# A change to a kernel

A Trainium2 kernel in raw Bass. Each change is traced through the code before it is run; then its result is given, and at the end why.

## The inputs

From the reference program:

~~~python
kernel_name = 'mk_vit_tower_cls_d1_tok_img768_r4_64a31e'
~~~

The reference program's inputs, by name, type and shape:

~~~text
x: float32 [4, 3, 512, 192]
cls_tok: float32 [1, 1, 192]
L0_tok_freq_bands: float32 [6]
L0_tok_W: float32 [192, 6912]
L0_attn_Wq: float32 [192, 64]
L0_attn_Wk: float32 [192, 64]
L0_attn_Wv: float32 [192, 192]
L0_attn_Wf: float32 [192, 64]
L0_attn_bf: float32 [64]
L0_attn_Wo: float32 [192, 192]
L0_attn_gamma: float32 [192]
L0_attn_beta: float32 [192]
L0_ffn_router_w: float32 [192, 8]
L0_ffn_w_gate: float32 [8, 192, 192]
L0_ffn_w_up: float32 [8, 192, 192]
L0_ffn_w_down: float32 [8, 192, 192]
L0_ffn_ws_gate: float32 [192, 768]
L0_ffn_ws_up: float32 [192, 768]
L0_ffn_ws_down: float32 [768, 192]
L0_ffn_sg_w: float32 [192, 1]
L0_ffn_sg_b: float32 [1]
~~~

## The kernel

This version passes the check below. Parts that the changes do not touch are left out, as marked.

~~~python
from contextlib import ExitStack
import numpy as np
import concourse.bass as bass
from concourse import mybir
F32 = mybir.dt.float32
F32R = mybir.dt.float32r
BF16 = mybir.dt.bfloat16
I32 = mybir.dt.int32
ALU = mybir.AluOpType
ACT = mybir.ActivationFunctionType
AX_X = mybir.AxisListType.X
P = 128
B = 4
C3 = 3
T = 512
D = 192
DB = D - P
NF = 6
M = 64
NE = 8
HS = 768
NCS = HS // P
NT = T // P
J = C3 * D
JC = J // P
NG = 2 * JC + 1
SLOTS = 3
CLS = 2
NR = NE + 2
# ... lines 30 to 36 stand in the diff
C_DEST, C_GATE = XD, XD + 1
GROUPS = (1, 2, 4, 5, 5, 5, 7, 5, 5)
# ... lines 39 to 47 left out
TWO_PI = float(np.float32(2.0 * np.pi))
# ... lines 49 to 51 left out
MAX_ODDS = float(np.float32(1e6) - np.float32(1.0))
CLIP = 20.0
# ... lines 54 to 64 stand in the diff
                     ("rank", NE), ("o_a", D), ("o_b", D), ("dest", 2 * NBLK), ("iota", NTILE)):
    PACK[name_] = (sum(n for _, n in PACK.values()), cols_)
PACKED = sum(n for _, n in PACK.values())
def build(nc, xT, wT, freqs, cls_tok, packed, wsa, wsb, wds, wea, web, wdea, wdeb, blank, slots, ydram, out):
    with ExitStack() as ctx:
        def sb(name, shape, dt=F32):
            return ctx.enter_context(nc.sbuf_tensor(name, shape, dt))
        def sem(name):
            return ctx.enter_context(nc.semaphore(name))
        with ExitStack() as first:
            w_tok = first.enter_context(nc.sbuf_tensor("w_tok", [P, NG, 2 * 3, D], F32))
            feat = first.enter_context(nc.sbuf_tensor("feat", [P, SLOTS, 6, T], F32))
# ... lines 77 to 104 left out
        f_col = sb("f_col", [P, NF + 3])
# ... lines 106 to 113 left out
        H = sb("H", [P, B, NT, D])
# ... lines 115 to 119 left out
        with nc.sbuf_tensor("r", [P, 7, T], F32) as r:
# ... lines 121 to 132 left out
        h_c = sb("h_c", [CLS, 1, D])
# ... lines 134 to 144 left out
        oh1, oh2 = sb("oh1", [P, NT + 1, NE]), sb("oh2", [P, NT + 1, NE])
        oh12 = sb("oh12", [P, NT + 1, NE], BF16)
# ... lines 147 to 157 left out
        posf = sb("posf", [P, NT + 1, 2])
        posi = sb("posi", [P, 2, NT + 1, 2], I32)
        em_z, em_r, em_w = sb("em_z", [1, NTILE, NE - 1]), sb("em_r", [1, NTILE]), sb("em_w", [1, NTILE])
        emap, emapi = sb("emap", [1, NTILE]), sb("emapi", [1, NTILE], I32)
        ps = ctx.enter_context(nc.psum_tensor("ps", [P, 8, 512], F32))
        R_E, R_PHI, R_S, R_P, R_C, R_QK, R_K = range(7)
# ... lines 164 to 195 stand in the diff
        yscat = [sem(f"yscat{i}") for i in range(NYR)]
        y_in = [sem(f"y_in{b}") for b in range(B)]
        def width(a):
            cls = a == 0
            return (CLS, CLS, 1) if cls else (T, P, NT)
# ... lines 201 to 218 left out
        def ranked(a):
            return NT + 1 if a == 1 else NT
# ... lines 221 to 243 left out
        def _(sp):
            def load_x(b, k):
                sem_ = xc_in[k]
                if k < JC:
                    sp.dma_start(x[:, k, :], xT[b, k * P:(k + 1) * P, :]).then_inc(sem_, 16)
                else:
                    for half in range(2):
                        sp.dma_start(x[half * DB:(half + 1) * DB, k, :], xT[b, JC * P:J, :]).then_inc(sem_, 16)
            def load_wt(k):
                if k < 2 * JC:
                    j0 = (k // 2) * P
                    src = wT[j0:j0 + P, :, :].rearrange("j (c q i) o -> j c q (i o)", c=2, q=2)[:, :, k % 2, :]
                    sp.dma_start(w_tok[:, k, :, :].rearrange("p (c i) o -> p c (i o)", c=2), src).then_inc(wt_in[k], 16)
                else:
# ... lines 258 to 269 stand in the diff
                if k % 2 == 0:
                    load_x(0, x_block(k))
                load_wt(k)
            sp.dma_start(raw_sa[:, :], wsa).then_inc(ws_in, 16)
            sp.dma_start(raw_sb[:, :], wsb).then_inc(ws_in, 16)
            def next_x(a):
                for k in range(JC + 1):
                    sp.wait_ge(r_ready, NG * a + min(2 * k + 2, NG))
                    load_x(a + 1, k)
            next_x(0)
            sp.dma_start(slots, blank).then_inc(blank_in, 16)
            sp.dma_start(w_down[:, :, :].rearrange("p c d -> p (c d)"), wds).then_inc(wds_in, 16)
            next_x(1)
            next_x(2)
            sp.wait_ge(tok_group, NG * B)
            for p in range(EP):
                cut = slice(p * NE // EP, (p + 1) * NE // EP)
                cols = slice(cut.start * 2 * D, cut.stop * 2 * D)
                sp.dma_start(raw_a[:, cut, :].rearrange("p e n -> p (e n)"), wea[:, cols]).then_inc(eraw_in, 16)
                sp.dma_start(raw_b[:, cut, :].rearrange("p e n -> p (e n)"), web[:, cols]).then_inc(eraw_in, 16)
            sp.wait_ge(esplit_done, EP)
            sp.dma_start(wd_ea[:, :, :].rearrange("p e d -> p (e d)"), wdea).then_inc(wde_in, 16)
            sp.dma_start(wd_eb[:, :, :].rearrange("p e d -> p (e d)"), wdeb).then_inc(wde_in, 16)
            sp.wait_ge(scat, scattered(B))
            s = 0
            for g, n in enumerate(GROUPS):
                if s >= NXS:
                    last = s + n - 1 - NXS
                    for i in range(NYR):
                        sp.wait_ge(yscat[i], 16 * (last // NYR + 1))
# ... lines 300 to 302 left out
            for i in range(NYR):
                sp.wait_ge(yscat[i], 16 * len(range(i, NTILE, NYR)))
# ... lines 305 to 309 left out
            for c in range(2):
                lo = c * NTOK + B * T
                sp.dma_start(y_cls[:, c, :], ydram[lo:lo + CLS, :]).then_inc(yc_in, 16)
            def store(b):
                sp.wait_ge(final_ready, b + 1)
                sp.dma_start(out[b, 1:T + 1, :].rearrange("(i p) d -> p i d", p=P), H[:, b, :, :]).then_inc(out_dma, 16)
            for b in range(B - 1):
                store(b)
# ... lines 318 to 325 stand in the diff
            def rounds(a, k):
                q = NG * a + k
                if not (q < SLOTS):
                    pool.wait_ge(tok_group, q - SLOTS + 1)
                if a == 0 and k == 0:
                    pool.wait_ge(f_in, 32)
                pool.wait_ge(xc_in[x_block(k)], x_parts(k) * (a + 1))
                for i in range(3):
# ... lines 334 to 339 stand in the diff
                if a >= 2:
                    pool.wait_ge(scat, scattered(a - 1))
                for a_ in ((0, 1) if a == 1 else (a,)):
                    TP, nt = width(a_)[1:]
                    b0 = NBLK - 1 if a_ == 0 else (a_ - 1) * NT
# ... lines 345 to 349 left out
            def scatter(a, t):
                if t == 0:
                    pool.wait_ge(blank_in, 16)
                    pool.wait_ge(payb_ready, a)
                    pool.wait_ge(gates_ready, a + 1)
                    pool.wait_ge(slots_ready, a)
# ... lines 356 to 378 left out
            for t in range(ranked(B)):
                scatter(B, t)
            for s in range(NTILE):
                y_scatter(s)
        @block.scalar
# ... lines 384 to 389 stand in the diff
                                   scale=TWO_PI).then_inc(sin_ready, 1)
                if 1 in halves:
                    act.activation(feat[:, k % SLOTS, 3:6, :], feat[:, k % SLOTS, 3:6, :], ACT.Sin,
                                   bias=half_pi[:, :], scale=-TWO_PI).then_inc(sin_ready, 1)
            def take_h(b):
                act.wait_ge(tok_group, NG * (b + 1))
# ... lines 396 to 401 left out
            def attn1(a):
                W, TP, nt = width(a)
                act.wait_ge(xpose1, a + 1)
                act.activation(xt_a[:, 0:W], ps[:, A0, 0:W], ACT.Copy).then_inc(xta_ready, 1)
# ... lines 406 to 416 left out
            def odds(a):
                W, TP, nt = width(a)
                act.wait_ge(f_psum, a + 1)
                act.activation(r[:, R_S, 0:W], ps[:, A0, 0:W], ACT.Exp, bias=neg_bf[:, :],
                               scale=-1.0).then_inc(odds_ready, 1)
                act.wait_ge(e_ready, a + 1)
                act.activation(r[:, R_E, 0:W], r[:, R_E, 0:W], ACT.Exp).then_inc(ee_ready, 1)
            def log_odds(a):
                W, TP, nt = width(a)
                act.wait_ge(oddsc_ready, a + 1)
                act.activation(r[:, R_S, 0:W], r[:, R_S, 0:W], ACT.Ln, bias=one[:, :], scale=1.0).then_inc(s_ready, 1)
# ... lines 428 to 443 left out
            def attn3(a):
                act.wait_ge(at_diag, a + 1)
                for j in range(NT - 1):
                    bank, c0 = score_place(j)
                    ins = act.activation(at[:, j, P:T - P * j], ps[:, bank, c0 + P:c0 + T - P * j], ACT.Copy)
                ins.then_inc(at_rest, 1)
            def attn6(a):
                W, TP, nt = width(a)
                act.wait_ge(xpose2, a + 1)
                act.activation(xt_a[:, 0:W], ps[:, A0, 0:W], ACT.Identity, bias=gb_a[:, 1:2],
                               scale=gb_a[:, 0:1]).then_inc(nta_ready, 1)
# ... lines 455 to 462 left out
            def router(a):
                W, TP, nt = width(a)
                act.wait_ge(dz_ready, a + 1)
                act.activation(ez[0:TP, 0:nt, :], dz[0:TP, 0:nt, :], ACT.Exp).then_inc(ez_ready, 1)
            def take_ranks(a):
                bank, c0 = rank_place(a)
                n = ranked(a) + 1
                act.wait_ge(rank_psum, a)
                act.activation(rks[:, 0:n, :].rearrange("p t e -> p (t e)"), ps[:, bank, c0:c0 + n * NE],
                               ACT.Copy).then_inc(rk_ready, 1)
            def silu(q):
                act.wait_ge(g_psum, q + 1)
                if q >= 2:
                    act.wait_ge(hid_ready, q - 1)
                act.activation(s_ring[:, q % 2, :], ps[:, shared_bank(q, 0), :], ACT.Silu).then_inc(silu_ready, 1)
# ... lines 478 to 484 left out
            def expert_hi(p):
                act.wait_ge(eraw_in, 32 * EP)
                cut = slice(p * NE // EP, (p + 1) * NE // EP)
                act.activation(e_hi[:, cut, :].rearrange("p e n -> p (e n)"),
                               raw_a[:, cut, :].rearrange("p e n -> p (e n)"), ACT.Copy)
                act.activation(e_b[:, cut, :].rearrange("p e n -> p (e n)"),
                               raw_b[:, cut, :].rearrange("p e n -> p (e n)"), ACT.Copy).then_inc(esplit_hi, 1)
            def tile_high(s):
# ... lines 493 to 495 left out
                act.activation(xhr[:, s % 2, :], ps[:, XT[s % 2], 0:2 * P], ACT.Copy).then_inc(rxh_ready, 1)
            def tile_silu(s):
                act.wait_ge(rgu_psum, s + 1)
                if s >= 2:
                    act.wait_ge(rhid_ready, s - 1)
                act.activation(sr[:, s % 2, :], ps[:, GU[s % 2], 0:D], ACT.Silu).then_inc(rsilu_ready, 1)
            def tile_hidden_t(s):
# ... lines 503 to 505 left out
                act.activation(htr[:, s % 2, :], ps[:, HT, 0:2 * P], ACT.Copy).then_inc(rhtr_ready, 1)
            def cls_silu(n):
# ... lines 508 to 513 stand in the diff
            sines(0, 1)
            sines(0, 2)
            attn1(0)
            sines(0, 3)
# ... lines 518 to 525 left out
            sines(0, 7)
            attn8(0)
            sines(0, 8)
            sines(1, 0)
            router(0)
# ... lines 531 to 540 stand in the diff
                sines(b, 4)
                take_v(b, 1)
# ... lines 543 to 549 left out
                sines(b, 6)
                sines(b, 7)
                attn6(b)
                sines(b, 8)
                attn8(b)
# ... lines 555 to 564 stand in the diff
                    take_v(B, 0)
                if q == Q_V23:
# ... lines 567 to 574 left out
                if q == Q_X2:
                    attn6(B)
                if q == Q_X3:
                    attn8(B)
                if q == Q_LG:
# ... lines 580 to 587 stand in the diff
                if 1 <= i < NTILE + 1:
# ... lines 589 to 591 left out
            silu(NQB)
# ... lines 593 to 597 left out
        def _(dve):
# ... lines 599 to 629 left out
            def remainders(a, k):
                q = NG * a + k
                s = k % SLOTS
                dve.wait_ge(n_ready, q + 1)
                for i in range(3):
                    fi = f_index(k, i)
# ... lines 636 to 644 stand in the diff
                    dve.wait_ge(cls_in, 16)
                elif 0 in parts:
                    dve.wait_ge(h_ready, a)
                layernorm(residual(a), normed(a), a, 0, TP, nt, xn_ready, parts=parts)
            def attn1(a):
                W, TP, nt = width(a)
                dve.wait_ge(xpose1, a + 1)
                dve.tensor_copy(xt_b[:, 0:W], ps[0:DB, A1, 0:W]).then_inc(xtb_ready, 1)
# ... lines 653 to 656 left out
            def clip_odds(a):
# ... lines 658 to 661 left out
                dve.scalar_tensor_tensor(r[:, R_PHI, 0:W], ps[:, A2, 0:W], 0.0, r[:, R_E, 0:W],
                                         ALU.max, ALU.add).then_inc(phi_ready, 1)
            def running_sum(a):
                W, TP, nt = width(a)
                dve.wait_ge(s_ready, a + 1)
                dve.tensor_tensor_scan(r[:, R_C, 0:W], one[:, 0:1].to_broadcast([P, W]), r[:, R_S, 0:W],
                                       0.0 if a == 0 else s_c[:, 0:1], ALU.mult, ALU.add).then_inc(scan_ready, 1)
# ... lines 669 to 672 left out
            def weigh_qk(a):
# ... lines 674 to 676 left out
                dve.scalar_tensor_tensor(r[:, R_QK, 0:W], r[:, R_PHI, 0:W], qk_scale[:, 0:1], r[:, R_P, 0:W],
                                         ALU.mult, ALU.mult).then_inc(qk_ready, 1)
# ... lines 679 to 683 left out
            def attn3(a):
                W, TP, nt = width(a)
                dve.wait_ge(at_psum, a + 1)
                for j in range(nt):
                    bank, c0 = score_place(j)
# ... lines 689 to 695 left out
            def divide(a):
                W, TP, nt = width(a)
                xn_ = normed(a)
                n = min(2, nt)
                dve.wait_ge(av_psum, a + 1)
                for i in range((nt + 1) // 2):
                    ins = dve.tensor_scalar(den[0:TP, 2 * i:2 * i + n], ps[0:TP, AV_BANK[i], 0:n * (D + 1)].rearrange(
                        "p (t d) -> p t d", d=D + 1)[:, :, D], DEN_EPS, None, ALU.add)
                ins.then_inc(den_ready, 1)
                dve.wait_ge(den_ready, a + 1)
                dve.reciprocal(rden[0:TP, 0:nt], den[0:TP, 0:nt]).then_inc(rden_ready, 1)
                dve.wait_ge(rden_ready, a + 1)
                for i in range(nt):
                    c0 = (i % 2) * (D + 1)
                    ins = dve.tensor_scalar(xn_[0:TP, i, 0:D], ps[0:TP, AV_BANK[i // 2], c0:c0 + D],
                                            rden[0:TP, i:i + 1], None, ALU.mult)
                ins.then_inc(hh_ready, 1)
                dve.wait_ge(hh_ready, a + 1)
            def norm_heads(a, parts=(0, 1, 2)):
                W, TP, nt = width(a)
                layernorm(normed(a), normed(a), a, 1, TP, nt, hn_ready, parts=parts)
            def attn5(a):
                divide(a)
                norm_heads(a)
# ... lines 720 to 724 left out
            def attn7(a, parts=(0, 1, 2)):
                W, TP, nt = width(a)
                h_ = residual(a)
                dve.wait_ge(wo_psum, a + 1)
                n = min(2, nt)
                for i in range((nt + 1) // 2):
                    ins = dve.tensor_tensor(
                        h_[0:TP, 2 * i:2 * i + n, :], h_[0:TP, 2 * i:2 * i + n, :],
                        ps[0:TP, WO_BANK[i], 0:n * D].rearrange("p (t d) -> p t d", d=D), ALU.add)
                ins.then_inc(h2_ready, 1)
                dve.wait_ge(h2_ready, a + 1)
                norm_rest(a, parts)
            def norm_rest(a, parts):
                W, TP, nt = width(a)
                if a >= 3 and 0 in parts:
                    dve.wait_ge(scat, scattered(a - 2))
                layernorm(residual(a), payload(a), a, 2, TP, nt, xn2_ready, twice=True, parts=parts)
            def attn8(a):
# ... lines 743 to 746 left out
                dve.tensor_tensor(xl_b_, ps[:, A1, 0:W], xh_b_.bitcast(F32), ALU.subtract).then_inc(xl_ready, 1)
            def router(a):
                W, TP, nt = width(a)
                step = [0]
                def next_(ins):
                    step[0] += 1
                    ins.then_inc(top_step, 1)
                    dve.wait_ge(top_step, TOPS * a + step[0])
# ... lines 755 to 758 left out
                dve.wait_ge(lg_psum, a + 1)
                next_(dve.tensor_copy(lg[0:TP, 0:nt, :], ps[0:TP, logit_bank(a), 0:16 * nt].rearrange(
                    "p (t n) -> p t n", n=16)[:, :, 0:NE + 1]))
                for row, (src, oh) in enumerate(zip((L, L2), choice(a))):
                    best, at_ = top[0:TP, 2 * row, 0:nt], top[0:TP, 2 * row + 1, 0:nt]
                    next_(dve.tensor_reduce(best, src, AX_X, ALU.max))
                    next_(dve.tensor_tensor(K, src, wide(best), ALU.is_equal))
                    next_(dve.tensor_tensor(K, K, ranks, ALU.mult))
                    next_(dve.tensor_reduce(at_, K, AX_X, ALU.max))
                    next_(dve.tensor_tensor(oh, K, wide(at_), ALU.is_equal))
# ... lines 769 to 774 stand in the diff
            def gates(a):
                W, TP, nt = width(a)
                step = [0]
                def next_(ins):
                    step[0] += 1
                    ins.then_inc(gt_step, 1)
                    dve.wait_ge(gt_step, GSTEPS * a + step[0])
                dve.wait_ge(ez_ready, a + 1)
                e, iz_ = ez[0:TP, 0:nt, :], iz[0:TP, 0:nt, :]
                om_, p2_ = om[0:TP, 0:nt], p2[0:TP, 0:nt]
# ... lines 785 to 793 stand in the diff
                    dve.wait_ge(scat, scattered(a - 1))
                dve.tensor_tensor(payload(a)[:, :, C_GATE], iz_[:, :, 0], om_, ALU.mult)
                dve.tensor_tensor(payload(a, 1)[:, :, C_GATE], p2_, om_, ALU.mult).then_inc(gates_ready, 1)
                assert step[0] == GSTEPS
            def places(a, parts=(0, 1, 2)):
                n = ranked(a)
                step = [(0, 9, 15)[parts[0]]]
                def next_(ins):
                    step[0] += 1
                    ins.then_inc(pos_step, 1)
                    dve.wait_ge(pos_step, PSTEPS * (a - 1) + step[0])
# ... lines 805 to 807 left out
                if 0 in parts:
                    dve.wait_ge(rk_ready, a)
# ... lines 810 to 821 left out
                if 1 in parts:
# ... lines 823 to 833 left out
                    ins.then_inc(slots_ready, 1)
# ... lines 835 to 849 left out
            def hidden(q):
                dve.wait_ge(u_psum, q + 1)
                dve.wait_ge(silu_ready, q + 1)
                if q >= 3:
                    dve.wait_ge(down_ready, q - 2)
                dve.tensor_tensor(hid_ring[:, q % 3, :], s_ring[:, q % 2, :], ps[:, shared_bank(q, 1), :],
                                  ALU.mult).then_inc(hid_ready, 1)
            def finish(f):
                dve.wait_ge(down_ready, NCS * (f + 1))
                for t in range(NT):
                    h_ = H[:, f, t, :]
                    ins = dve.scalar_tensor_tensor(h_, ps[:, DN0 + t // 2, (t % 2) * D:(t % 2 + 1) * D],
                                                   alpha[:, f * NT + t:f * NT + t + 1], h_, ALU.mult, ALU.add)
                ins.then_inc(out_ready, 1)
# ... lines 864 to 871 left out
            def expert_lo(p):
                cut = slice(p * NE // EP, (p + 1) * NE // EP)
                dve.wait_ge(esplit_hi, p + 1)
                dve.tensor_tensor(e_lo[:, cut, :].rearrange("p e n -> p (e n)"),
                                  raw_a[:, cut, :].rearrange("p e n -> p (e n)"),
                                  e_hi[:, cut, :].rearrange("p e n -> p (e n)").bitcast(F32), ALU.subtract)
                low = e_b[DB:P, cut, :].rearrange("p e n -> p (e n)")
                dve.tensor_tensor(low, raw_b[DB:P, cut, :].rearrange("p e n -> p (e n)"), low.bitcast(F32),
                                  ALU.subtract).then_inc(esplit_done, 1)
# ... lines 881 to 898 left out
            def cls_hidden(n):
                dve.wait_ge(siluc_ready, n + 1)
                u = ps[0:CLS, CLS_UP[n], :].rearrange("p (j h m) -> p j h m", j=2, h=2)
                dve.tensor_tensor(hid_cls[:, n, :, :], s_cls[:, n, :, :], u[:, :, 1, :], ALU.mult).then_inc(hidc_ready, 1)
            def cls_hidden_t():
                dve.wait_ge(htc_psum, 1)
                dve.tensor_copy(ht_cls[:, :], ps[:, CLS_UP[0], 0:NCS * CLS]).then_inc(htc_ready, 1)
            def cls_shared():
                dve.wait_ge(downc_ready, 1)
                dve.scalar_tensor_tensor(h_c[:, 0, :], ps[0:CLS, CLS_UP[1], 0:D], alphas(0)[:, 0:1], h_c[:, 0, :],
                                         ALU.mult, ALU.add).then_inc(sharedc_ready, 1)
# ... lines 910 to 912 left out
            def combine(b):
                dve.wait_ge(y_in[b], 32)
                if b < B - 1:
                    dve.wait_ge(out_ready, b + 1)
                h_ = flat(H[:, b, :, :])
                dve.tensor_tensor(h_, h_, flat(yin[:, 0, b, :, :]), ALU.add).then_inc(done_step, 1)
                dve.wait_ge(done_step, b + 1)
                ins = dve.tensor_tensor(h_, h_, flat(yin[:, 1, b, :, :]), ALU.add)
                if b < B - 1:
                    ins.then_inc(final_ready, 1)
                else:
                    ins.then_inc(done_step, 1)
                    dve.wait_ge(done_step, b + 2)
            def cls_combine():
                dve.wait_ge(yc_in, 32)
                h_ = h_c[:, 0, :]
                dve.tensor_tensor(h_, h_, y_cls[:, 0, :], ALU.add).then_inc(sharedc_ready, 1)
                dve.wait_ge(sharedc_ready, 2)
                dve.tensor_tensor(h_, h_, y_cls[:, 1, :], ALU.add).then_inc(finalc_ready, 1)
# ... lines 932 to 939 left out
                dve.memset(t_[:, :], 0.0)
# ... lines 941 to 947 stand in the diff
            dve.tensor_scalar(neg_bf, neg_bf, -1.0, None, ALU.mult)
            dve.tensor_copy(causal_bf[:, :], causal).then_inc(consts_ok, 1)
            remainders(0, 2)
            attn1(0)
# ... lines 952 to 955 left out
            dve.tensor_tensor(wrb[DB:P, :], wr_raw[DB:P, 1, :], wrb[DB:P, :].bitcast(F32),
                              ALU.subtract).then_inc(router_split, 1)
# ... lines 958 to 971 left out
            remainders(0, 8)
            remainders(1, 0)
            router(0)
            for b in range(1, B):
                remainders(b, 1)
# ... lines 977 to 989 stand in the diff
                running_sum(b)
                weigh_qk(b)
                if b >= 2:
                    places(b - 1, [0])
                remainders(b, 5)
# ... lines 995 to 1001 left out
                if b >= 2:
                    places(b - 1, [2])
                remainders(b, 8)
                attn7(b)
# ... lines 1006 to 1019 stand in the diff
                if q == Q_V23:
# ... lines 1021 to 1052 stand in the diff
                    tile_out(i - 3)
            hidden(NQB)
            for n in range(3):
# ... lines 1056 to 1085 stand in the diff
                                        feat[:, k % SLOTS, i, t * P:(t + 1) * P], w_tok[:, k, i, :],
                                        start=(k == 0 and i == 0 and t % 2 == 0), stop=(k == NG - 1 and i == 5),
                                        skip_group_check=True)
                ins.then_inc(tok_group, 1)
            def attn1(a):
                W, TP, nt = width(a)
                xn_ = normed(a)
                pe.wait_ge(xn_ready, a + 1)
                for i in range(nt):
                    pe.transpose(ps[:, A0, i * P:i * P + TP], xn_[0:TP, i, 0:P], ident[0:TP, 0:TP])
                for i in range(nt):
                    ins = pe.transpose(ps[0:DB, A1, i * P:i * P + TP], xn_[0:TP, i, P:D], ident[0:TP, 0:TP])
                ins.then_inc(xpose1, 1)
# ... lines 1099 to 1122 left out
            def attn3(a):
# ... lines 1124 to 1129 left out
                for j in range(nt):
                    bank, c0 = score_place(j)
# ... lines 1132 to 1134 left out
            def attn5(a):
# ... lines 1136 to 1163 left out
            def attn7(a):
                W, TP, nt = width(a)
                pe.wait_ge(nta_ready, a + 1)
                pe.wait_ge(ntb_ready, a + 1)
                def place(i):
                    return ps[0:TP, WO_BANK[i // 2], (i % 2) * D:(i % 2 + 1) * D]
                for i in range(nt):
                    pe.matmul(place(i), xt_a[:, i * P:i * P + TP], wo_a[:, :], start=(i % 2 == 0), stop=False,
                              skip_group_check=True)
                for i in range(nt):
                    ins = pe.matmul(place(i), xt_b[:, i * P:i * P + TP], wo_b[:, :], start=False, stop=True,
                                    skip_group_check=True)
                ins.then_inc(wo_psum, 1)
# ... lines 1177 to 1185 left out
            def router(a):
                W, TP, nt = width(a)
                xh_a_, xl_a_, xh_b_, xl_b_ = operands(a)
                pe.wait_ge(xh_ready, a + 1)
                pe.wait_ge(xl_ready, a + 1)
                if a >= 1:
                    pe.wait_ge(dz_ready, a)
                for i in range(nt):
                    o, c = ps[0:TP, logit_bank(a), 16 * i:16 * i + NR], slice(i * P, i * P + TP)
                    pe.matmul(o, xh_a_[:, c], wra_hi[:, :], start=True, stop=False)
                    pe.matmul(o, xh_a_[:, c], wra_lo[:, :], start=False, stop=False)
                    pe.matmul(o, xl_a_[:, c], wra_hi[:, :], start=False, stop=False)
                    pe.matmul(o, xh_b_[:, c], wrb[:, :], start=False, stop=False)
                    ins = pe.matmul(o, xl_b_[:, c], wrb[:, :], start=False, stop=True)
                ins.then_inc(lg_psum, 1)
# ... lines 1201 to 1207 stand in the diff
                pe.matmul(ps[:, bank, c0:c0 + n * NE], causal_bf[:, :], oh12[:, 0:n, :].rearrange("p t e -> p (t e)"),
                          start=True, stop=False, skip_group_check=True)
                for d in range(1, n):
                    pe.matmul(ps[:, bank, c0 + d * NE:c0 + n * NE], ones_bf[:, :],
                              oh12[:, 0:n - d, :].rearrange("p t e -> p (t e)"), start=False, stop=(d == n - 1),
# ... lines 1213 to 1216 left out
                ins.then_inc(rank_psum, 1)
# ... lines 1218 to 1223 left out
            def up_one(q, i):
                f, c = q // NCS, q % NCS
                bank = shared_bank(q, i)
                if i == 0 and q >= 2:
                    pe.wait_ge(hid_ready, q - 1)
                if i == 1 and q >= 1:
                    pe.wait_ge(silu_ready, q)
                if q in (1, 2) and bank in TOK[1]:
                    pe.wait_ge(h_ready, B)
                if NQB <= q < NQB + 2:
# ... lines 1234 to 1240 stand in the diff
                up_one(q, 0)
                up_one(q, 1)
            def down(q):
                f, c = q // NCS, q % NCS
                pe.wait_ge(hid_ready, q + 1)
                if q == 0:
                    pe.wait_ge(h_ready, B)
                    pe.wait_ge(dz_ready, B)
                    pe.wait_ge(wds_in, 16)
                if c == 0 and f >= 1:
                    pe.wait_ge(out_ready, f)
                for t in range(NT):
# ... lines 1253 to 1258 stand in the diff
                    pe.wait_ge(xs_in[group_of(s)], 16)
                if s >= 2:
                    pe.wait_ge(rxl_ready, s - 1)
                pe.transpose(ps[:, XT[s % 2], 0:P], xs[:, s % NXS, 0:P], ident)
                pe.transpose(ps[:, XT[s % 2], P:2 * P], xs[:, s % NXS, P:XD], ident).then_inc(rxt_psum, 1)
            def tile_up(s, e):
                o = ps[:, GU[s % 2], 0:2 * D]
                def of(w):
                    return w[:, bass.ds(e, 1), :].rearrange("p e n -> p (e n)")
                pe.wait_ge(rxh_ready, s + 1)
# ... lines 1269 to 1274 stand in the diff
                pe.matmul(o, xh[:, 0:P], of(e_hi), start=True, stop=False)
                pe.matmul(o, xh[:, 0:P], of(e_lo), start=False, stop=False)
# ... lines 1277 to 1279 left out
            def tile_hidden_t(s):
                pe.wait_ge(rhid_ready, s + 1)
# ... lines 1282 to 1286 left out
                pe.transpose(ps[:, HT, P:2 * P], hidt[:, s % 2, P:2 * P], ident).then_inc(rht_psum, 1)
# ... lines 1288 to 1298 left out
            def cls_up():
                pe.wait_ge(rxl_ready, NTILE)
                pe.wait_ge(rhtr_ready, NTILE)
# ... lines 1302 to 1366 left out
            for q in range(NQB):
# ... lines 1368 to 1382 left out
                if q == Q_WO:
                    attn7(B)
                if q == Q_X3:
                    attn8(B)
                if q == Q_LG:
# ... lines 1388 to 1395 stand in the diff
                if i < NTILE:
# ... lines 1397 to 1405 stand in the diff
                    tile_down(i - 3, expert.pop(i - 3))
                if i == NTILE:
                    up_one(NQB, 0)
            up_one(NQB, 1)
            cls_up()
            up(NQB + 1)
# ... lines 1412 to 1422 stand in the diff
    import concourse.bacc as bacc
    from concourse.bass_utils import run_bass_kernel_spmd
# ... lines 1425 to 1485 left out
~~~

## The check

Each version is built for the chip and then run in the instruction-level simulator with its race detector on. The run must end, and the outputs must be finite and agree with the reference within bounds. A version can fail by a data race, a semaphore race, a deadlock, NaN or inf, wrong values, a read of memory that it has not written, or a refusal by the build. The simulator fills memory that was never written with NaN and refuses most reads of bytes that still belong to an earlier tile. The race detector takes semaphore waits and drains, with what follows from them, as order. Queue order serves between TensorE's matmuls and transposes, except in the row-tile case below; on another engine it does not order a compute instruction's write after an earlier compute instruction's read, whatever the distance. It also counts as data races, when nothing orders them, two engines on one PSUM bank and 32-partition quadrant, reads included; two matmuls from different row tiles of one tiling mode into one bank and quadrant; and two Pool instructions in which different Q7 cores both read or both write the same 16 partitions, the cores being counted from each operand's start partition. A wait on an engine's compute instruction covers its earlier compute instructions. Most reads of SBUF or PSUM bytes last written under another tensor's name are refused, padding included.

## Change 1, to the kernel above

~~~diff
--- before.py
+++ after.py
@@ -30,7 +30,7 @@
 NTOK = B * T + CLS
 NBLK = B * NT + 1
 NQ = B * NCS
-NQB = 20
+NQB = 19
 NTILE = (2 * NTOK - NE) // P + NE
 XD = D + DB
 ROW = XD + 2
@@ -54,11 +54,12 @@
 FAR = 1e30
 TOK = ((0, 1), (2, 3))
 DN0, RT, A0, A1, A2 = 3, 4, 5, 6, 7
-XT, GU, HT, YB = (5, 6), (0, 1), 7, 2
+XT, GU, HT, YB = (5, 6), (0, 2), 7, 1
 CLS_UP = (5, 6, 7)
 AV_BANK, WO_BANK = (A2, A1), (A1, A0)
-Q_X1, Q_QKV, Q_V23, Q_RK3, Q_SCORES, Q_AV, Q_X2, Q_WO, Q_X3, Q_LG, Q_RK = 1, 2, 3, 4, 5, 6, 8, 9, 11, 12, 14
-Q_SPLIT = (7, 10, 13, 15)
+Q_X1, Q_QKV, Q_V23, Q_RK3, Q_SCORES, Q_AV, Q_X2, Q_WO, Q_X3, Q_LG, Q_RK = 1, 2, 3, 4, 5, 6, 8, 9, 11, 12, 13
+Q_HI = (5, 8, 11, 13)
+Q_LO = (6, 9, 12, 14)
 PACK = {}
 for name_, cols_ in (("ident", P), ("causal", P), ("qk_a", 2 * M), ("qk_b", 2 * M), ("ff_a", 2 * M), ("ff_b", 2 * M),
                      ("v_a", D), ("v_b", D), ("neg_bf", 1), ("gb_a", 2), ("gb_b", 2), ("wr", 2 * NR), ("sgb", 1),
@@ -164,32 +165,32 @@
         at = r[:, 0:4, :]
         xt_b = r[DB:P, R_K, :]
         names = """w_small f_in ws_in wds_in wde_in cls_in blank_in split_hi split_done router_split consts_ok
-            n_ready r_raw r_ready sin_ready tok_group
+            n_first r_first sin_first wt_first n_ready r_raw r_ready sin_ready tok_group
             h_ready ln_step xn_ready xpose1 xta_ready xtb_ready qk_psum f_psum v01_psum v23_psum v_ready
             e_ready ee_ready odds_ready oddsc_ready s_ready scan_ready c_ready p_ready phi_ready
             qk_ready k_in at_psum at_diag at_rest state_psum state_ready av_psum den_ready rden_ready hh_ready hn_ready
             xpose2 nta_ready ntb_ready wo_psum h2_ready xn2_ready xpose3 xh_ready xl_ready
-            lg_psum top_step dz_ready ez_ready gt_step gates_ready rank_psum rk_ready pos_step slots_ready emap_ready
+            lg_psum top_step dz_ready ez_ready gt_step oh_ready gates_ready rank_psum rk_ready pos_step slots_ready emap_ready
             payb_ready scat
-            g_psum u_psum silu_ready hid_ready down_ready out_ready
+            g_psum u_psum silu_ready hid_ready down_ready down_half out_ready
             eraw_in esplit_hi esplit_done rxt_psum rxh_ready rxl_ready rgu_psum rsilu_ready rhid_ready
             rht_psum rhtr_ready rdn_psum ry_ready hidt_zero
             gc_psum siluc_ready hidc_ready htc_psum htc_ready downc_ready sharedc_ready
-            yc_in done_step final_ready finalc_ready out_dma clsout_dma"""
+            yc_in done_step last_half final_ready finalc_ready out_dma clsout_dma"""
         S = {n: sem(n) for n in names.split()}
         (w_small, f_in, ws_in, wds_in, wde_in, cls_in, blank_in, split_hi, split_done, router_split, consts_ok,
-         n_ready, r_raw, r_ready, sin_ready, tok_group,
+         n_first, r_first, sin_first, wt_first, n_ready, r_raw, r_ready, sin_ready, tok_group,
          h_ready, ln_step, xn_ready, xpose1, xta_ready, xtb_ready, qk_psum, f_psum, v01_psum, v23_psum, v_ready,
          e_ready, ee_ready, odds_ready, oddsc_ready, s_ready, scan_ready, c_ready, p_ready, phi_ready,
          qk_ready, k_in, at_psum, at_diag, at_rest, state_psum, state_ready, av_psum, den_ready, rden_ready, hh_ready, hn_ready,
          xpose2, nta_ready, ntb_ready, wo_psum, h2_ready, xn2_ready, xpose3, xh_ready, xl_ready,
-         lg_psum, top_step, dz_ready, ez_ready, gt_step, gates_ready, rank_psum, rk_ready, pos_step, slots_ready, emap_ready,
+         lg_psum, top_step, dz_ready, ez_ready, gt_step, oh_ready, gates_ready, rank_psum, rk_ready, pos_step, slots_ready, emap_ready,
          payb_ready, scat,
-         g_psum, u_psum, silu_ready, hid_ready, down_ready, out_ready,
+         g_psum, u_psum, silu_ready, hid_ready, down_ready, down_half, out_ready,
          eraw_in, esplit_hi, esplit_done, rxt_psum, rxh_ready, rxl_ready, rgu_psum, rsilu_ready, rhid_ready,
          rht_psum, rhtr_ready, rdn_psum, ry_ready, hidt_zero,
          gc_psum, siluc_ready, hidc_ready, htc_psum, htc_ready, downc_ready, sharedc_ready,
-         yc_in, done_step, final_ready, finalc_ready, out_dma, clsout_dma) = (S[n] for n in names.split())
+         yc_in, done_step, last_half, final_ready, finalc_ready, out_dma, clsout_dma) = (S[n] for n in names.split())
         wt_in = [sem(f"wt_in{k}") for k in range(NG)]
         xc_in = [sem(f"xc_in{k}") for k in range(JC + 1)]
         xs_in = [sem(f"xs_in{g}") for g in range(len(GROUPS))]
@@ -258,12 +259,11 @@
                     for half in range(2):
                         src = wT[JC * P:J, :, :].rearrange("j (c f) o -> j c f o", f=2)[:, :, half, :]
                         sp.dma_start(w_tok[half * DB:(half + 1) * DB, k, :, :], src).then_inc(wt_in[k], 16)
-            for half in range(2):
-                sp.dma_start(f_col[half * DB:(half + 1) * DB, :],
-                             freqs[half:half + 1, :].to_broadcast([DB, NF + 3])).then_inc(f_in, 16)
             load_x(0, 0)
-            load_wt(0)
-            sp.dma_start(h_c[:, 0, :], cls_tok[0:1, :].to_broadcast([CLS, D])).then_inc(cls_in, 16)
+            for c in range(2):
+                src = wT[0:P, :, :].rearrange("j (c q i) o -> j c q (i o)", c=2, q=2)[:, c, 0, :]
+                sp.dma_start(w_tok[:, 0, 3 * c:3 * c + 3, :].rearrange("p i o -> p (i o)"), src).then_inc(
+                    (wt_first, wt_in[0])[c], 16)
             load_wt(1)
             sp.dma_start(pack[:, :], packed).then_inc(w_small, 16)
             for k in range(2, NG):
@@ -318,8 +318,12 @@
             sp.wait_ge(finalc_ready, 1)
             for b in range(B):
                 sp.dma_start(out[b, 0:1, :], h_c[0:1, 0, :]).then_inc(clsout_dma, 16)
-            store(B - 1)
-            sp.wait_ge(out_dma, 16 * B)
+            for half, ready in enumerate((last_half, final_ready)):
+                sp.wait_ge(ready, (1, B)[half])
+                t0 = half * NT // 2
+                sp.dma_start(out[B - 1, 1 + t0 * P:1 + (t0 + NT // 2) * P, :].rearrange("(i p) d -> p i d", p=P),
+                             H[:, B - 1, t0:t0 + NT // 2, :]).then_inc(out_dma, 16)
+            sp.wait_ge(out_dma, 16 * (B + 1))
             sp.wait_ge(clsout_dma, 16 * B)
         @block.gpsimd
         def _(pool):
@@ -334,6 +338,8 @@
                     fi = f_index(k, i)
                     ins = pool.tensor_scalar(feat[:, k % SLOTS, i, :].bitcast(I32), x[:, x_block(k), :],
                                              f_col[:, fi:fi + 1], 1.0, ALU.mult, ALU.mult)
+                    if q == 0 and i < 2:
+                        ins.then_inc(n_first, 1)
                 ins.then_inc(n_ready, 1)
             def second_payload(a):
                 pool.wait_ge(xn2_ready, a + 1)
@@ -384,6 +390,12 @@
         def _(act):
             def sines(a, k, halves=(0, 1)):
                 q = NG * a + k
+                if q == 0:
+                    for i in range(3):
+                        act.wait_ge((r_first, r_ready)[i // 2], (i + 1, 1)[i // 2])
+                        ins = act.activation(feat[:, 0, i, :], feat[:, 0, i, :], ACT.Sin, scale=TWO_PI)
+                        ins.then_inc((sin_first, sin_ready)[i // 2], 1)
+                    halves = (1,)
                 if 0 in halves:
                     act.wait_ge(r_ready, q + 1)
                     act.activation(feat[:, k % SLOTS, 0:3, :], feat[:, k % SLOTS, 0:3, :], ACT.Sin,
@@ -508,6 +520,10 @@
                 act.wait_ge(gc_psum, n + 1)
                 g = ps[0:CLS, CLS_UP[n], :].rearrange("p (j h m) -> p j h m", j=2, h=2)
                 act.activation(s_cls[:, n, :, :], g[:, :, 0, :], ACT.Silu).then_inc(siluc_ready, 1)
+            for half in range(2):
+                act.dma_start(f_col[half * DB:(half + 1) * DB, :],
+                              freqs[half:half + 1, :].to_broadcast([DB, NF + 3])).then_inc(f_in, 16)
+            act.dma_start(h_c[:, 0, :], cls_tok[0:1, :].to_broadcast([CLS, D])).then_inc(cls_in, 16)
             act.wait_ge(consts_ok, 1)
             act.activation(warm[:, :], half_pi[:, :], ACT.Sin)
             sines(0, 0)
@@ -531,10 +547,10 @@
             take_h(0)
             for b in range(1, B):
                 sines(b, 1)
+                sines(b, 2)
+                attn1(b)
                 if b >= 2:
                     router(b - 1)
-                sines(b, 2)
-                attn1(b)
                 sines(b, 3)
                 odds(b)
                 take_v(b, 0)
@@ -555,10 +571,10 @@
                 if b + 1 < B:
                     sines(b + 1, 0)
                 take_h(b)
-            router(B - 1)
             for q in range(NQB):
                 silu(q)
                 if q == Q_X1:
+                    router(B - 1)
                     attn1(B)
                 if q == Q_QKV:
                     odds(B)
@@ -580,8 +596,8 @@
                     router(B)
                 if q == Q_RK:
                     take_ranks(B)
-                if q in Q_SPLIT:
-                    expert_hi(Q_SPLIT.index(q))
+                if q in Q_HI:
+                    expert_hi(Q_HI.index(q))
             for i in range(NTILE + 2):
                 if i < NTILE:
                     tile_high(i)
@@ -636,9 +652,17 @@
                     ins = dve.scalar_tensor_tensor(feat[:, s, i, :], x[:, x_block(k), :], f_col[:, fi:fi + 1],
                                                    feat[:, s, i, :].bitcast(I32), ALU.mult, ALU.subtract)
                 ins.then_inc(r_raw, 1)
-                dve.wait_ge(r_raw, q + 1)
+                dve.wait_ge(r_raw, q + 3)
                 dve.tensor_scalar(feat[:, s, 3:6, :].bitcast(I32), feat[:, s, 0:3, :].bitcast(I32), 0x7FFFFFFF, None,
                                   ALU.bitwise_and).then_inc(r_ready, 1)
+            def first_remainders():
+                for i in range(3):
+                    dve.wait_ge((n_first, n_ready)[i // 2], (i + 1, 1)[i // 2])
+                    dve.scalar_tensor_tensor(feat[:, 0, i, :], x[:, 0, :], f_col[:, i:i + 1],
+                                             feat[:, 0, i, :].bitcast(I32), ALU.mult, ALU.subtract).then_inc(r_raw, 1)
+                    dve.wait_ge(r_raw, i + 1)
+                    dve.tensor_scalar(feat[:, 0, 3 + i, :].bitcast(I32), feat[:, 0, i, :].bitcast(I32), 0x7FFFFFFF,
+                                      None, ALU.bitwise_and).then_inc((r_first, r_ready)[i // 2], 1)
             def attn0(a, parts=(0, 1, 2)):
                 W, TP, nt = width(a)
                 if a == 0:
@@ -769,6 +793,9 @@
                     if row == 0:
                         next_(dve.scalar_tensor_tensor(L2, oh, -FAR, L, ALU.mult, ALU.add))
                 assert step[0] == TOPS
+                if a >= 1:
+                    n = ranked(a)
+                    dve.tensor_tensor(oh12[:, 0:n, :], oh1[:, 0:n, :], oh2[:, 0:n, :], ALU.add).then_inc(oh_ready, 1)
                 dve.tensor_tensor(dz[0:TP, 0:nt, 0], top[0:TP, 2, 0:nt], top[0:TP, 0, 0:nt], ALU.subtract)
                 dve.tensor_scalar(dz[0:TP, 0:nt, 1], lg[0:TP, 0:nt, NE], sgb[0:TP, 0:1], -1.0, ALU.add,
                                   ALU.mult).then_inc(dz_ready, 1)
@@ -785,9 +812,6 @@
                 next_(dve.tensor_scalar(iz_, e, 1.0, None, ALU.add))
                 next_(dve.reciprocal(iz_, iz_))
                 dve.tensor_copy(alphas(a), iz_[:, :, 1])
-                if a >= 1:
-                    n = ranked(a)
-                    dve.tensor_tensor(oh12[:, 0:n, :], oh1[:, 0:n, :], oh2[:, 0:n, :], ALU.add)
                 dve.tensor_tensor(p2_, e[:, :, 0], iz_[:, :, 0], ALU.mult)
                 next_(dve.tensor_scalar(om_, iz_[:, :, 1], -1.0, 1.0, ALU.mult, ALU.add))
                 if a >= 2:
@@ -941,7 +965,7 @@
             dve.memset(ones_bf[:, :], 1.0)
             dve.memset(oh1[:, :, :], 0.0)
             dve.memset(oh2[:, :, :], 0.0)
-            remainders(0, 0)
+            first_remainders()
             remainders(0, 1)
             attn0(0)
             dve.wait_ge(w_small, 16)
@@ -977,13 +1001,13 @@
                 attn0(b)
                 if b == 1:
                     gates(0)
-                else:
-                    router(b - 1)
                 remainders(b, 2)
                 attn1(b)
                 if b >= 2:
+                    router(b - 1)
+                remainders(b, 3)
+                if b >= 2:
                     gates(b - 1)
-                remainders(b, 3)
                 negatives(b)
                 clip_odds(b)
                 remainders(b, 4)
@@ -1006,14 +1030,15 @@
                 if b + 1 < B:
                     remainders(b + 1, 0)
                 attn8(b)
-            attn0(B)
-            router(B - 1)
+            attn0(B, [0, 1])
             for q in range(NQB):
                 hidden(q)
                 if q == 0:
-                    gates(B - 1)
+                    attn0(B, [2])
+                    router(B - 1)
                 if q == Q_X1:
                     attn1(B)
+                    gates(B - 1)
                 if q == Q_QKV:
                     negatives(B)
                     clip_odds(B)
@@ -1021,32 +1046,44 @@
                     running_sum(B)
                     weigh_qk(B)
                 if q == Q_RK3:
-                    places(B - 1, [0, 1])
+                    places(B - 1, [0])
                 if q == Q_SCORES:
                     attn3(B)
+                    places(B - 1, [1])
+                if q == Q_AV:
                     places(B - 1, [2])
+                if q in Q_LO:
+                    expert_lo(Q_LO.index(q))
                 if q == Q_AV:
-                    attn5(B)
+                    divide(B)
+                    norm_heads(B, [0])
+                if q == Q_AV + 1:
+                    norm_heads(B, [1])
+                    norm_heads(B, [2])
                 if q == Q_X2:
                     attn6(B)
+                    finish(0)
                 if q == Q_WO:
-                    attn7(B)
+                    attn7(B, [0])
+                if q == Q_WO + 1:
+                    norm_rest(B, [1])
+                    norm_rest(B, [2])
                 if q == Q_X3:
                     attn8(B)
                 if q == Q_LG:
                     router(B)
+                if q == Q_RK:
                     gates(B)
-                if q == Q_RK:
                     places(B, [0, 1])
+                if q == Q_RK + 1:
                     places(B, [2])
-                if q >= 1 and q % NCS == 0:
-                    finish(q // NCS - 1)
-                if q in Q_SPLIT:
-                    expert_lo(Q_SPLIT.index(q))
+                    finish(1)
             dve.memset(hidt[:, :, D:2 * P], 0.0).then_inc(hidt_zero, 1)
             for i in range(NTILE + 3):
                 if i < NTILE:
                     tile_low(i)
+                if i == 0:
+                    finish(2)
                 if 1 <= i < NTILE + 1:
                     tile_hidden(i - 1)
                 if i >= 3:
@@ -1056,30 +1093,44 @@
                 cls_hidden(n)
             hidden(NQB + 1)
             cls_hidden_t()
+            hidden(NQB + 2)
             combine(0)
-            hidden(NQB + 2)
             cls_shared()
+            hidden(NQB + 3)
             combine(1)
-            hidden(NQB + 3)
             combine(2)
+            hidden(NQB + 4)
+            combine(3)
             cls_combine()
-            combine(3)
-            dve.wait_ge(down_ready, NQ)
             for t in range(NT):
+                if t == 0:
+                    dve.wait_ge(down_half, 1)
+                if t == NT // 2:
+                    dve.wait_ge(down_ready, NQ)
                 h_ = H[:, B - 1, t, :]
                 ins = dve.scalar_tensor_tensor(h_, ps[:, DN0 + t // 2, (t % 2) * D:(t % 2 + 1) * D],
                                                alpha[:, (B - 1) * NT + t:(B - 1) * NT + t + 1], h_, ALU.mult, ALU.add)
+                if t == NT // 2 - 1:
+                    ins.then_inc(last_half, 1)
             ins.then_inc(final_ready, 1)
         @block.tensor
         def _(pe):
             def project(a, k):
                 q = NG * a + k
-                if a == 0:
+                if q == 0:
+                    pe.wait_ge(wt_first, 16)
+                elif a == 0:
                     pe.wait_ge(wt_in[k], x_parts(k))
                 elif a >= 2 and k == 0:
                     pe.wait_ge(h_ready, a - 1)
                 for i in range(6):
-                    if i % 3 == 0:
+                    if q == 0 and i < 2:
+                        pe.wait_ge(sin_first, i + 1)
+                    if q == 0 and i in (2, 3):
+                        pe.wait_ge(sin_ready, i - 1)
+                    if q == 0 and i == 3:
+                        pe.wait_ge(wt_in[0], 16)
+                    if q >= 1 and i % 3 == 0:
                         pe.wait_ge(sin_ready, 2 * q + 1 + i // 3)
                     for t in range(NT):
                         ins = pe.matmul(ps[:, TOK[a % 2][t // 2], (t % 2) * D:(t % 2 + 1) * D],
@@ -1201,7 +1252,7 @@
             def ranks(a):
                 n = ranked(a)
                 bank, c0 = rank_place(a)
-                pe.wait_ge(gates_ready, a + 1)
+                pe.wait_ge(oh_ready, a)
                 if a == B - 1:
                     pe.wait_ge(phi_ready, B + 1)
                 total = ps[:, bank, c0 + n * NE:c0 + (n + 1) * NE]
@@ -1234,7 +1285,7 @@
                     if bank == YB:
                         pe.wait_ge(ry_ready, NTILE)
                     else:
-                        pe.wait_ge(rhid_ready, NTILE - (NTILE - 1 - bank) % 2)
+                        pe.wait_ge(rhid_ready, NTILE - (NTILE - 1 - GU.index(bank)) % 2)
                 xh_a_, xl_a_, xh_b_, xl_b_ = operands(f + 1)
                 product(ps[:, bank, :], c, i, xh_a_, xl_a_, xh_b_, xl_b_).then_inc((g_psum, u_psum)[i], 1)
             def up(q):
@@ -1253,6 +1304,8 @@
                     ins = pe.matmul(ps[:, DN0 + t // 2, (t % 2) * D:(t % 2 + 1) * D],
                                     hid_ring[:, q % 3, t * P:(t + 1) * P], w_down[:, c, :],
                                     start=(c == 0 and t % 2 == 0), stop=(c == NCS - 1), skip_group_check=True)
+                    if q == NQ - 1 and t == NT // 2 - 1:
+                        ins.then_inc(down_half, 1)
                 ins.then_inc(down_ready, 1)
             def tile_x(s):
                 if s == sum(GROUPS[0:group_of(s)]):
@@ -1269,6 +1322,7 @@
                 pe.wait_ge(rxl_ready, s + 1)
                 if s == 0:
                     pe.wait_ge(esplit_done, EP)
+                    pe.wait_ge(silu_ready, NQB)
                 if s >= 2:
                     pe.wait_ge(rhid_ready, s - 1)
                 xh, xl = xhr[:, s % 2, :], xlr[:, s % 2, :]
@@ -1388,8 +1442,8 @@
                     router(B)
                 if q == Q_RK:
                     ranks(B)
-                if q >= 1:
-                    down(q - 1)
+                if q >= 2:
+                    down(q - 2)
             pe.wait_ge(emap_ready, 1)
             expert = {}
             for i in range(NTILE + 3):
@@ -1397,9 +1451,11 @@
                     tile_x(i)
                     expert[i] = pe.value_load(emapi[0:1, i:i + 1], min_val=0, max_val=NE - 1)
                 if i == 0:
-                    down(NQB - 1)
+                    down(NQB - 2)
                 if 1 <= i < NTILE + 1:
                     tile_up(i - 1, expert[i - 1])
+                if i == 1:
+                    down(NQB - 1)
                 if 2 <= i < NTILE + 2:
                     tile_hidden_t(i - 2)
                 if i >= 3:
@@ -1412,11 +1468,13 @@
             down(NQB)
             cls_hidden_t()
             up(NQB + 2)
+            down(NQB + 1)
             cls_down()
-            down(NQB + 1)
             up(NQB + 3)
             down(NQB + 2)
+            up(NQB + 4)
             down(NQB + 3)
+            down(NQB + 4)
 def kernel(x, cls_tok, L0_tok_freq_bands, L0_tok_W, L0_attn_Wq, L0_attn_Wk, L0_attn_Wv, L0_attn_Wf, L0_attn_bf,
            L0_attn_Wo, L0_attn_gamma, L0_attn_beta, L0_ffn_router_w, L0_ffn_w_gate, L0_ffn_w_up, L0_ffn_w_down,
            L0_ffn_ws_gate, L0_ffn_ws_up, L0_ffn_ws_down, L0_ffn_sg_w, L0_ffn_sg_b):
~~~

### Trace

1. Hunks, in order.
- Constants: `NQB` 20→19; `GU` (0,1)→(0,2); `YB` 2→1; `Q_RK` 14→13; `Q_SPLIT` becomes `Q_HI`/`Q_LO`.
- New semaphores `n_first r_first sin_first wt_first oh_ready down_half last_half`.
- SP: block-0 weights as two DMAs; `f_col` and `h_c` loads leave SP; last store in two halves, final wait `16 * (B + 1)`.
- Pool: `n_first` on the first two products.
- ACT: per-feature sines for q=0; three DMAs issued; `router(b-1)` later; `expert_hi` at 5,8,11,13.
- DVE: `r_raw` wait q+3; `first_remainders`; `oh12` written in `router`; gates, places, norms and finishes moved; tail reordered.
- PE: `project` q=0 waits; `ranks` waits `oh_ready`; `GU.index(bank)`; `down` lags by two; `silu_ready` wait in `tile_up`; `down_half`; new tail.

2. Start chain, Pool to DVE. Products i=0,1 raise `n_first` to 1, 2; i=2 raises `n_ready` to 1. `first_remainders` waits 1, 2, then `n_ready` 1. `f_col` and `x` reach DVE through Pool's waits on `f_in` 32 and `xc_in[0]`. Is `f_in` still 32? The two ACT DMAs add 16 each, and 32 needs both complete. The Trainium skill (DMA: Bandwidth & Descriptors) allows plain DMAs from ACT. The literal column `i` matches `f_index(0,i)` if block 0 takes frequencies 0..2, as the weight rearrange with q=k%2=0 suggests; `f_index` itself is left out.

3. `r_raw`: q=0 adds three, so after q=1 it is 4 = q+3, and after q=35 it is 38. `r_ready` gets one per q (i=2 at q=0), so the SP waits `NG * a + min(2 * k + 2, NG)` keep their meaning.

4. ACT q=0: waits `r_first` 1, 2 and `r_ready` 1. DVE's `bitwise_and`, which reads feature i, is the instruction that signals, so ACT overwrites afterwards. `sin_ready` goes 1 at i=2, then 2 from `halves = (1,)`. PE waits `sin_first` 1, 2, then `sin_ready` 1, 2 at i=2, 3. Weights c=0 fill 0:3 under `wt_first`, c=1 fill 3:6 under `wt_in[0]`, waited at i=3. At q=1 PE waits `sin_ready` 3 and 4, agreeing.

5. `oh12` in `router`. It reads oh1/oh2 after `next_` waits. Could `ranks(a-1)` still be reading the old `oh12`? `places(a-1,[0])` waits `rk_ready` a-1, which ACT raises after `rank_psum`; it stands before `router(a)` on DVE: loop b=2 for a=2, q=4 against q=12 for a=4. Closed. `oh_ready` counts 1 per a≥1, so `ranks(a)` waits a. The logit bank was copied out before `oh_ready`, so a rank write there is ordered too. `gates` keeps its `next_` count, as the removed line was not inside `next_`.

6. Loop b: DVE is now attn0, remainders 2, attn1, router(b-1), remainders 3, gates(b-1). ACT is sines 2, attn1, router(b-1), sines 3. Does anything cycle? `router` on DVE needs `lg_psum`; PE's router already had to precede project(b,2), since DVE formerly blocked on it before remainders 2. PE's ranks formerly waited for gates, which followed DVE attn1, so it follows PE attn1. `gates` needs `ez`, and ACT gives it after `dz_ready`. No cycle. `ez` and `dz` reuse is ordered through `gates(a-1)` before `router(a)`.

7. Head of the B loop. DVE: attn0 parts 0,1; hidden(0); part 2; router(3); hidden(1), attn1(4), gates(3). ACT: silu(0), silu(1), router(3), attn1(4). PE up(1) needs `silu_ready` 1, attn1(B) needs `xn_ready` 5, given before router(3). `down(0)` now stands at trip 2 and waits `dz_ready` 4. All satisfied. The body of `layernorm` is left out; each split call passes `parts` in order 0,1,2, and no other norm lies between.

8. Did the lagged `down` carry a wait that is lost? The old trip q-1 `down(q-2)` waited `hid_ready` q-1; `up(q)` waits `hid_ready` q-1 itself. Nothing is lost inside the loop. `hid_ring`: hidden(q) waits `down_ready` q-2, i.e. down(q-3), issued at trip q-1. Good at q=3 (down(0), trip 2) and q=18 (down(15), trip 17).

9. Finishes. `finish(0)` at q=8 needs `down_ready` 6: down(5), trip 7. down(6) at trip 8 waits `out_ready` 1. `finish(1)` at q=14 needs 12: down(11), trip 13; down(12) at trip 14 waits 2. `finish(2)` at i=0 needs 18: down(17)=`down(NQB - 2)` at i=0; down(18) at i=1 waits 3. Banks 3 and 4 are not restarted before being read.

10. Banks at the tile switch. The wait pairs in `up_one` fit a ring (2q+i)%3; its definition is left out. q=17: g 1, u 2. q=18: g 0, u 1. tile_up(0) writes bank 0, last read by silu(18): closed by `pe.wait_ge(silu_ready, NQB)`. tile_up(1) writes bank 2, read by hidden(17): down(17) waited `hid_ready` 18. First tile_down, i=3, writes bank 1, read by hidden(18): down(18) at i=1 waited 19. Closed.

11. Switch back. `NTILE` = 4092//128+8 = 39. q=19 g in bank 2, index 1: 39-(37%2)=38, tile 37, the last odd one. u in bank 0: 39-0=39, tile 38. q=20 g in bank 1 = `YB`: `ry_ready` 39; u in bank 2 again 38. The old `bank` subtraction would have given parity 0 for bank 2; `GU.index` corrects it.

12. Experts: hi at 5,8,11,13, lo at 6,9,12,14, each lo after its hi. ACT waits `eraw_in 32 * EP`, all of it issued after `tok_group` 36, so the moved time does not remove the order against the tower's projection weights. Whether `r` shares those bytes stands in left-out lines. Raw and split expert tensors would be 5×12,288 = 61,440 B, within w_tok+feat (78,336 B), so placement there is plausible.

13. Q_RK=13: PE ranks(4) needs `oh_ready` 4 from router(4) at DVE 12. ACT take_ranks at 13, DVE gates needs `ez` from ACT at 12 and `scat` for a=3, whose places ended at q=6. `places` step starts 0, 9, 15 cover the single-part calls.

14. Tail. PE: up(20), down(19), cls_hidden_t, up(21), down(20), cls_down, up(22), down(21), up(23), down(22), down(23). DVE hidden(21) needs `down_ready` 19, hidden(22) 20, hidden(23) 21, all issued before or beside the matching up. cls_shared needs cls_down, whose input is signalled before hidden(21). ACT must run silu through 23: lines 593 to 597 are left out, including the vector decorator; the remaining space fits a range loop better than three explicit calls.

15. Last batch. combine(3) finishes with `done_step` 5 waited. `down_half` rises on the t=1 matmul of q=23, so bank 3 is complete while PE writes bank 4; DVE reads bank 3 only, then waits `down_ready` 24 for bank 4. SP stores rows 1..256 after `last_half`, 257..512 after `final_ready` 4; DVE writes t=2,3 meanwhile, disjoint bytes. `out_dma` is 3+2 = 5 increments, 80.

16. Weighing. No fault was found. The riskiest new access is tile_up(0) into bank 0 while silu(18) may read it, closed by `pe.wait_ge(silu_ready, NQB)`. Residual risk lies in left-out lines: the silu tail and the memory sharing of the expert tensors. The forecast is a pass.

Verdict before the run: it passes the check (chance of passing: 82 in 100).

### Result

The version passed the check. It also gave the right result on a Trainium2 chip.

## Why change 1 passed

A near version deadlocked:

~~~text
DeadlockException: Deadlock detected!
simulate(): machine quiescent with 15 timeline(s) still parked — deadlock:
  Core 0: DVE waits for PE, PE waits for DVE.
  Core 0: DVE is stuck at I-3219 (EventSemaphore, just before kernel.py:921): rdn_psum (Sem193) is 37 and must be >= 38. PE I-6834 (Matmult, kernel.py:1350) would add 1, but comes 12 instructions after I-6814, where PE is stuck; 1 more instruction would add to it.
  Core 0: PE is stuck at I-6814 (Matmult, kernel.py:1270): ry_ready (Sem194) is 37 and must be >= 39. DVE I-3220 (TensorScalarPtr, kernel.py:921) would add 1, but comes 1 instruction after I-3219, where DVE is stuck; 1 more instruction would add to it.
[cut]
~~~

From that version to this one:

~~~diff
--- before.py
+++ after.py
@@ -55,5 +55,5 @@
 TOK = ((0, 1), (2, 3))
 DN0, RT, A0, A1, A2 = 3, 4, 5, 6, 7
-XT, GU, HT, YB = (5, 6), (0, 1), 7, 2
+XT, GU, HT, YB = (5, 6), (0, 2), 7, 1
 CLS_UP = (5, 6, 7)
 AV_BANK, WO_BANK = (A2, A1), (A1, A0)
@@ -1286,5 +1286,5 @@
                         pe.wait_ge(ry_ready, NTILE)
                     else:
-                        pe.wait_ge(rhid_ready, NTILE - (NTILE - 1 - bank) % 2)
+                        pe.wait_ge(rhid_ready, NTILE - (NTILE - 1 - GU.index(bank)) % 2)
                 xh_a_, xl_a_, xh_b_, xl_b_ = operands(f + 1)
                 product(ps[:, bank, :], c, i, xh_a_, xl_a_, xh_b_, xl_b_).then_inc((g_psum, u_psum)[i], 1)
@@ -1323,4 +1323,5 @@
                 if s == 0:
                     pe.wait_ge(esplit_done, EP)
+                    pe.wait_ge(silu_ready, NQB)
                 if s >= 2:
                     pe.wait_ge(rhid_ready, s - 1)
~~~

The place most easily broken is `up_one(NQB, 0)`, issued on PE at `i == NTILE`, trip 39. By then PE has issued `tile_down` only through tile 36, so `ry_ready` can reach 37. Tiles 37 and 38 follow on the same queue, in trips 40 and 41.

`NQB = 19` changes the bank of that product. The definition of `shared_bank` is left out; a ring (2q+i)%3 fits and gives bank 2. The near version had `YB` = 2, so the branch `pe.wait_ge(ry_ready, NTILE)` applied. The message shows this: PE needs `ry_ready` 39 and has 37, while DVE needs `rdn_psum` 38, which only a later PE matmul gives. DVE's next instruction would raise `ry_ready`. That is a cycle.

Here `YB` is 1 and `GU` is (0, 2), so bank 2 is gate bank index 1. The wait is `rhid_ready` at 39 - 37 % 2 = 38. DVE gives it from `tile_hidden(37)` in trip 38, and its `tile_up(37)` is already issued. Bank 1 first comes at q=20, after the loop, where `ry_ready` 39 can be met.

The deciding rule comes from the code and the message: PE's queue holds later matmuls behind a blocked wait.

The trace in hindsight. Step 11 decided it: q=19's gate product in bank 2 waits `rhid_ready` 38, and `YB` first comes at q=20. It did not set that wait against its place at trip 39, before `tile_down` of tiles 37 and 38, which is what the near run turned on. Step 16 ranked `tile_up(0)` riskiest; that access is also ordered by `rxh_ready`, since ACT issues `silu(18)` before `tile_high(0)`.

Steps 10 and 11 inferred the ring from left-out lines. Steps 2, 7, 12 and 14 also leaned on left-out lines (frequency indices, `layernorm`, sharing of expert tensors, the silu tail). The pass settles these doubts for the simulator; the chip run gave the right result.

To carry over. When a loop bound that selects a rotating PSUM bank changes, recompute the bank of each product hoisted into the next phase, and check that the wait its branch takes can be met by work issued before it on that engine's queue.
